# A change to a kernel

A Trainium2 kernel in raw Bass. Each change is traced through the code before it is run; then its result is given, and at the end why.

## The inputs

From the reference program:

~~~python
kernel_name = 'mk_flamingo_gated_d2_seqx_r8_b286d2'
~~~

The reference program's inputs, by name, type and shape:

~~~text
x: float32 [4, 256, 128]
ctx_512: float32 [4, 512, 64]
g_xattn: float32 [2]
g_ffn: float32 [2]
L0_xattn_Wk: float32 [128, 128]
L0_xattn_bk: float32 [128]
L0_xattn_Wq: float32 [128, 128]
L0_xattn_bq: float32 [128]
L0_xattn_Wv: float32 [128, 128]
L0_xattn_bv: float32 [128]
L0_xattn_Wck: float32 [64, 128]
L0_xattn_bck: float32 [128]
L0_xattn_Wcq: float32 [128, 128]
L0_xattn_bcq: float32 [128]
L0_xattn_Wcv: float32 [64, 128]
L0_xattn_bcv: float32 [128]
L0_xattn_Wp: float32 [128, 128]
L0_xattn_bp: float32 [128]
L0_ffn_gate_w: float32 [8, 128]
L0_ffn_wi_gate: float32 [8, 512, 128]
L0_ffn_wi_up: float32 [8, 512, 128]
L0_ffn_wo: float32 [8, 128, 512]
L1_xattn_Wq: float32 [128, 128]
L1_xattn_bq: float32 [128]
L1_xattn_Wk: float32 [64, 128]
L1_xattn_bk: float32 [128]
L1_xattn_Wv: float32 [64, 128]
L1_xattn_bv: float32 [128]
L1_ffn_Wg: float32 [8, 128]
L1_ffn_bg: float32 [8]
L1_ffn_w1: float32 [8, 256, 128]
L1_ffn_w2: float32 [8, 128, 128]
~~~

## The kernel

This version passes the check below. Parts that the changes do not touch are left out, as marked.

~~~python
from contextlib import ExitStack
import concourse.bass as bass
from concourse import mybir
F32 = mybir.dt.float32
BF16 = mybir.dt.bfloat16
U32 = mybir.dt.uint32
ALU = mybir.AluOpType
ACT = mybir.ActivationFunctionType
AX = mybir.AxisListType
P = 128
BANK = 512
EPS = 1e-5
CAPACITY_FACTOR = 1.25
NEG = -1.0e30
Q_PART = (0, 0, 0, 1, 1, 2)
K_PART = (0, 1, 2, 0, 1, 0)
B_Q, B_CQ, B_K = range(3)
def flamingo_gated_kernel(nc, a, out):
    B, S, D = a["x"].shape
    SC, DC = a["ctx_512"].shape[1:]
    H = 16
    HD = D // H
    SCALE = float(HD) ** -0.5
    NT = B * S // P
    QT = S // P
    NC = B * SC // P
    CT = SC // P
    TOK = B * S
    E = a["L0_ffn_gate_w"].shape[0]
    NF0 = a["L0_ffn_wi_gate"].shape[1] // P
    NF1 = a["L1_ffn_w1"].shape[1] // 2 // P
# ... lines 32 to 46 stand in the diff
            return ctx.enter_context(nc.sbuf_tensor(name, shape, dt))
        def sem(name):
            return ctx.enter_context(nc.semaphore(name))
# ... lines 50 to 73 left out
        ident = sb("ident", [P, P])
        ident_b = sb("ident_b", [P, P], BF16)
        mask_b = sb("mask_b", [P, P], BF16)
        upto_b = sb("upto_b", [P, P], BF16)
        ones_b = sb("ones_b", [P, KW], BF16)
        iota_e = sb("iota_e", [P, E])
        half_neg = sb("half_neg", [P, NT])
# ... lines 81 to 87 left out
        h_t = sb("h_t", [P, TOK])
        c_t = sb("c_t", [DC + 1, NC * P])
# ... lines 90 to 107 stand in the diff
        nmax_p = sb("nmax_p", [P, 2, QT, 2 * PAR, 3, PAIR // 2], BF16)
        nmax_t = sb("nmax_t", [2 * PAR * 3 * PAIR // 2, 2, S], BF16)
        o_sb = sb("o_sb", [P, 2, 2 * QT, QUAD, HA])
        o_rec = sb("o_rec", [P, 2, 2 * QT, QUAD])
        o_n = sb("o_n", [P, 2, 2 * QT, QUAD, HD])
# ... lines 113 to 121 left out
        w_top = sb("w_top", [P, 2, NT])
        pick = sb("pick", [P, 2, NT, E])
# ... lines 124 to 136 stand in the diff
        assert 0 < ST_ROWS[2] <= P and SLOTS % 64 == 0
        ZROWS = E * SLOTS
        rows_in = nc.dram_tensor("rows_in", [ZROWS, D + 1], F32, kind="Internal").ap()
        rows_back = nc.dram_tensor("rows_back", [2 * TOK, D], F32, kind="Internal").ap()
# ... lines 141 to 144 left out
        slot = sb("slot", [P, 2, NT])
# ... lines 146 to 148 left out
        back_f = sb("back_f", [P, E, 3])
        back_at = sb("back_at", [P, E, 3], U32)
# ... lines 151 to 162 stand in the diff
        p1 = qk[:, :, 0:SC]
        p1_t = qk_r[:, :, 0:SC]
# ... lines 165 to 167 left out
        psum = ctx.enter_context(nc.psum_tensor("psum", [P, 8 * BANK], F32))
        def bank(i, n=1):
            return psum[:, i * BANK:(i + n) * BANK]
        in_x = sem("in_x")
        in_ctx = sem("in_ctx")
# ... lines 173 to 180 stand in the diff
        rstd_in = [sem(f"rstd_in{i}") for i in range(4)]
        h_in = [sem(f"h_in{i}") for i in range(4)]
        job_done = sem("job_done")
        job_act = sem("job_act")
        high_act = sem("high_act")
        rest_in = sem("rest_in")
# ... lines 187 to 193 stand in the diff
        mrow_in = [sem(f"mrow_in{n}") for n in range(2 * B)]
        s2_full = sem("s2_full")
        p_in = sem("p_in")
        masked = sem("masked")
        pv_done = sem("pv_done")
# ... lines 199 to 205 stand in the diff
        yt_full = sem("yt_full")
        yt_act = sem("yt_act")
# ... lines 208 to 221 left out
        zeroed = sem("zeroed")
# ... lines 223 to 254 left out
        def linker(eng, s):
            count = [0]
            def link(ins):
                count[0] += 1
                ins.then_inc(s, 1)
                eng.wait_ge(s, count[0])
# ... lines 261 to 270 left out
        def wait_taken(eng, j):
            eng.wait_ge(job_act, taken_count(j))
        NPART = 2 * B
        PP = PAIR // 2
        def units_of(part):
            first = PP * (part % 2)
            u = [("cross", part, t, pair) for t in range(QT) for pair in range(first, first + PP)]
            u += [("late", part, 1, g) for g in range(first // 2, (first + PP) // 2)]
            return u + [("early", part, 0, first // 4)]
        TURN_LAG = 2
        N1 = len(units_of(0))
        pass1 = []
        for n in range(NPART):
# ... lines 284 to 286 left out
            pass1 += u
        pass1.append(("turn", NPART - 1))
# ... lines 289 to 297 stand in the diff
        def k_cols(kind):
            return kind * S
        NHT = TOK // BANK
        TPH = BANK // P
        def expert_weights(e):
            return [a["L0_ffn_wi_gate"][e].rearrange("(n f) d -> f n d", f=P),
# ... lines 304 to 312 stand in the diff
        KV1_BANK = [2, 3, 4, 5] * 2
        N_IN_LATE = 11
        N_IN_W = 14
        UNITS1 = [(s, e) for s in range(NHT) for e in range(E)]
        CHOOSE_AFTER, WEIGH_AFTER = 2, 3
        HALF_AFTER = 1
        DN_BANK = [6, 7, 1, 0]
# ... lines 320 to 351 stand in the diff
                count[0] += 1
            def load_late():
# ... lines 354 to 359 left out
                load(b1_row[:, :], a["L1_xattn_bq"].unsqueeze(0))
                for w, n in ((w1_k, "k"), (w1_v, "v")):
# ... lines 362 to 394 stand in the diff
                        for m, w in enumerate(expert_weights(e)):
                            sp.dma_start(raw[:, e, m, :, :], w).then_inc(raw_in[e], 16)
            sp.wait_ge(put_out, 16 * 2 * NT)
            for e in range(E):
                first = e * SLOTS
                sp.dma_start(xs[:, e, 0:2, :], rows_in[first:first + 2 * P, :].rearrange("(p t) d -> p t d", t=2))\
                    .then_inc(xs_in[e], 16)
                sp.dma_start(xs[0:ST_ROWS[2], e, 2, :], rows_in[first + 2 * P:first + SLOTS, :]).then_inc(xs_in[e], 16)
            w1 = a["L1_ffn_w1"].rearrange("e (m p) d -> m p e d", m=2)
            raw1_of = [w1[0], w1[1], a["L1_ffn_w2"].rearrange("e d f -> d e f")]
            for e in range(E):
                if e + NRAW < E:
                    sp.wait_ge(tr_full[0], 3 * (e + 1))
                    for m, w in enumerate(expert_weights(e + NRAW)):
                        sp.dma_start(raw[:, e % NRAW, m, :, :], w).then_inc(raw_in[e % NRAW], 16)
                    if 1 <= e <= 3:
                        sp.dma_start(raw1[:, :, e - 1, :], raw1_of[e - 1]).then_inc(raw1_in, 16)
                if e == E - 1:
                    for i in range(2):
                        sp.wait_ge(eo_out[i], 16 * 3 * (E // 2))
                    back = rows_back.rearrange("(k t p) d -> k p t d", k=2, p=P)
                    for s in range(NHT):
                        half = slice(s * TPH, (s + 1) * TPH)
                        for k in range(2):
                            sp.dma_start(got[:, k, half, :], back[k, :, half, :]).then_inc(got_in[s], 16)
            out_v = out.rearrange("b (t p) d -> p (b t) d", p=P)
            for s in range(NHT):
                sp.wait_ge(x4_in, s + 1)
                sp.dma_start(out_v[:, s * TPH:(s + 1) * TPH, :], x_sb[:, s * TPH:(s + 1) * TPH, :]).then_inc(stored, 16)
            sp.wait_ge(stored, 16 * NHT)
        @block.gpsimd
        def _(pool):
            link = linker(pool, pool_step)
            made = [0]
            def const(ins):
# ... lines 430 to 449 stand in the diff
                    pool.wait_ge(stats_in[i], (s + 1) * TPH)
                    link(pool.tensor_scalar(ln_rstd[:, half], ln_mv[:, half, 1], EPS, None, ALU.add))
                    pool.tensor_tensor(ln_rstd[:, half], ln_rstd[:, half], half_neg[:, half],
                                       ALU.pow).then_inc(rstd_in[i], 1)
            rstd(0)
            link(pool.memset(mask_b[:, :], 0.0))
            const(pool.affine_select(out=mask_b[:, :], in_=mask_b[:, :], pattern=[[-1, P]], compare_op=ALU.is_ge,
                                     fill=NEG, base=0, channel_multiplier=1))
            const(pool.affine_select(out=upto_b[:, :], in_=ones_b[:, 0:P], pattern=[[1, P]], compare_op=ALU.is_ge,
                                     fill=0.0, base=0, channel_multiplier=-1))
            const(pool.iota(iota_e[:, :], pattern=[[1, E]], base=0, channel_multiplier=0,
                            allow_small_or_imprecise_dtypes=True))
            const(pool.iota(h_rows[:, :, D], pattern=[[P, NT]], base=1, channel_multiplier=1,
# ... lines 463 to 465 left out
            const(pool.iota(rank_off[:, 2:3], pattern=[[1, 1]], base=2 * P, channel_multiplier=1,
                            allow_small_or_imprecise_dtypes=True))
            link(pool.tensor_scalar(rank_off[:, :], rank_off[:, :], CAPACITY - 0.5, float(TOK), ALU.is_ge, ALU.mult))
            const(pool.tensor_scalar(rank_off[:, :], rank_off[:, :], -1.0, None, ALU.add))
# ... lines 470 to 482 stand in the diff
                pool.wait_ge(parts_in, SPLIT_DVE)
                pool.tensor_tensor(qk_r[:, b % 2, :], qk[:, b % 2, :], parts[:, b, 0, :],
                                   ALU.subtract).then_inc(rest_in, 1)
            for b in range(SPLIT_DVE, B):
                pool.wait_ge(mid_in, b - SPLIT_DVE + 1)
                pool.tensor_tensor(parts[:, b, 2, :], qk_r[:, b % 2, :], parts[:, b, 1, :],
                                   ALU.subtract).then_inc(parts_in, 1)
            def normalise(n):
# ... lines 491 to 495 left out
                b, at = n // (H // QUAD), n % (H // QUAD) * QUAD * HD
                pool.tensor_tensor(y_sb[:, QT * b:QT * (b + 1), at:at + QUAD * HD],
                                   o_n[:, n % 2, 0:QT].rearrange("p t h d -> p t (h d)"),
                                   o_n[:, n % 2, QT:2 * QT].rearrange("p t h d -> p t (h d)"),
                                   ALU.add).then_inc(y_in, 1)
            def add_bias():
# ... lines 502 to 504 left out
                pool.tensor_tensor(x1_sb[:, :, :], x_sb[:, :, :], bp_g[:, :].unsqueeze(1).to_broadcast([P, NT, D]),
                                   ALU.add).then_inc(xb_in, 1)
# ... lines 507 to 514 stand in the diff
                    normalise(head // QUAD - 3)
            normalise(NHEAD // QUAD - 3)
            normalise(NHEAD // QUAD - 2)
            normalise(NHEAD // QUAD - 1)
            rstd(1)
            pool.wait_ge(zeroed, 16 * N_ZERO)
# ... lines 521 to 539 left out
        def _(act):
            link = linker(act, act_step)
            count = [0]
            def load(dst, src):
                act.dma_start(dst, src).then_inc(in_w, 16)
# ... lines 545 to 559 left out
            act.wait_ge(in_w, 16 * N_IN_W)
            act.activation(tanh_g[:, :], gates[:, :], ACT.Tanh).then_inc(tanh_in, 1)
            for j, (kind, i, engine) in enumerate(jobs):
# ... lines 563 to 567 left out
                src, dst = bank(j % 8), qk[:, i % 2, :]
                if kind == "ct":
                    act.activation(c_t[0:DC, i * BANK:(i + 1) * BANK], src[0:DC, :], ACT.Copy).then_inc(job_act, 1)
                elif kind == "xt":
                    act.activation(h_t[:, i * BANK:(i + 1) * BANK], src, ACT.Copy).then_inc(job_act, 1)
                elif kind == "bias":
                    act.activation(b_col[:, :], src[:, 0:3], ACT.Copy).then_inc(job_act, 1)
# ... lines 575 to 582 left out
                elif kind == "v":
                    act.activation(v_aug[:, QT * i:QT * (i + 1), :, 0:HD],
                                   src[:, 0:QT * D].rearrange("p (t h d) -> p t h d", t=QT, h=H),
                                   ACT.Copy).then_inc(job_act, 1)
                elif kind == "cv":
                    act.activation(v_aug[:, NT + CT * i:NT + CT * (i + 1), :, 0:HD],
                                   src.rearrange("p (t h d) -> p t h d", t=CT, h=H), ACT.Copy).then_inc(job_act, 1)
                else:
                    act.activation(dst[:, QW + S:XW], src[:, :], ACT.Copy).then_inc(job_act, 1)
                    if i >= SPLIT_DVE:
                        act.wait_ge(job_act, taken_count(j))
                        act.activation(parts[:, i, 0, :], dst, ACT.Copy).then_inc(high_act, 1)
            for b in range(SPLIT_DVE, B):
                act.wait_ge(rest_in, b + 1)
                act.activation(parts[:, b, 1, :], qk_r[:, b % 2, :], ACT.Copy).then_inc(mid_in, 1)
            def take_values(n):
                act.wait_ge(pv_done, n + 1)
                if n >= 1:
                    act.wait_ge(o_full, n)
                act.activation(ot_sb[:, :], bank(O_BANK), ACT.Copy).then_inc(ot_in, 1)
            act.wait_ge(parts_in, B)
            parts_under = {}
# ... lines 605 to 624 stand in the diff
                act.wait_ge(ht_full[i], 1)
                act.activation(h_t[:, 0:BANK], bank(0), ACT.Copy).then_inc(ht_act[i], 1)
            def weigh(layer):
                act.wait_ge(gap_in[layer], 1)
                act.activation(e_gap[:, :], gap[:, :], ACT.Exp).then_inc(e_gap_in[layer], 1)
            def take_weights(e, j):
# ... lines 631 to 634 left out
                act.activation(w_t[:, e % 2, j, :], bank(k % 2), ACT.Copy).then_inc(wt_in[0], 1)
            def routed_experts():
                def take_down(e):
# ... lines 638 to 641 left out
                    act.activation(eo[0:ST_ROWS[2], e % 2, 2], bank(6)[0:ST_ROWS[2], 2 * D:3 * D],
                                   ACT.Copy).then_inc(dn_taken[0], 1)
# ... lines 644 to 656 left out
            def dense_experts():
                take_ht(3)
                act.activation(table[:, :], half_neg[:, 0:1], ACT.Silu)
                for i in range(len(UNITS1)):
# ... lines 661 to 663 left out
                    act.activation(sg[:, i % 2, :], bank(2 + 2 * (i % 2)), ACT.Silu).then_inc(sg_in[1], 1)
# ... lines 665 to 670 left out
            for j in range(2 * B):
                act.wait_ge(kv1_full, j + 1)
                src = bank(KV1_BANK[j])
                if j < B:
                    act.activation(k1_t[:, j * BANK:(j + 1) * BANK], src, ACT.Copy).then_inc(kv1_act, 1)
                else:
                    dst = v1[:, CT * (j - B):CT * (j - B + 1), :]
                    act.activation(dst, src.rearrange("p (t d) -> p t d", t=CT), ACT.Copy).then_inc(kv1_act, 1)
            routed_experts()
            act.activation(table[:, :], half_neg[:, 0:1], ACT.Exp)
            for e in range(E):
                act.wait_ge(tr_full[1], e + 1)
                act.activation(w1_t[:, e], bank(e % 2)[:, 0:3 * P].rearrange("p (m f) -> p m f", m=3),
                               ACT.Copy).then_inc(wt_in[1], 1)
# ... lines 685 to 697 left out
        def _(dve):
            link = linker(dve, dve_step)
            def permute_weights():
                dve.wait_ge(in_w, 16 * N_IN_W)
# ... lines 702 to 714 left out
            def normalise(i, s, x):
                dve.wait_ge(rstd_in[i], s + 1)
# ... lines 717 to 723 stand in the diff
            permute_weights()
            for s in range(NHT):
                normalise(0, s, x_sb)
            def split(b, first, end, last):
                cols = slice(first, end)
                link(dve.tensor_copy(parts[:, b, 0, cols], qk[:, b, cols]))
                ins = dve.tensor_tensor(qk_r[:, b, cols], qk[:, b, cols], parts[:, b, 0, cols], ALU.subtract)
# ... lines 731 to 735 left out
                link(dve.tensor_copy(parts[:, b, 1, cols], qk_r[:, b, cols]))
                ins = dve.tensor_tensor(parts[:, b, 2, cols], qk_r[:, b, cols], parts[:, b, 1, cols], ALU.subtract)
                if last:
                    ins.then_inc(parts_in, 1)
            dve.wait_ge(job_act, taken_count(job_at("ck", 0)))
# ... lines 741 to 747 stand in the diff
            def split_max(n):
                dve.wait_ge(s1_free, split_after[n] + 1)
                whole = nmax[:, n % 2].rearrange("p t k (r q) -> p t (k r) q", q=PP)
                part = [nmax_p[:, n % 2, :, :, i, :] for i in range(3)]
                link(dve.tensor_copy(part[0], whole))
# ... lines 753 to 770 stand in the diff
                src = bank(2 * (i % 2), 2)
                if u[0] == "turn":
                    if u[1] >= 2:
                        dve.wait_ge(mrow_in[u[1] - 2], 16 * 2 * PAR)
                    dve.tensor_copy(nmax_t[:, u[1] % 2, :],
                                    src[0:2 * PAR * 3 * PP, 0:S // 2].bitcast(BF16)).then_inc(s1_free, 1)
                else:
                    kind, b, t, g = u
                    n = {"cross": 1, "late": 2, "early": 4}[kind]
                    g %= PP // n
                    dst = nmax[:, b % 2, t, int(kind == "cross"), :].rearrange("p (r q) -> p r q", r=PAR)
                    dve.tensor_reduce(dst[:, :, n * g:n * (g + 1)],
                                      src.rearrange("p (r q k) -> p r q k", r=PAR, q=n),
                                      AX.X, ALU.max, negate=True).then_inc(s1_free, 1)
                    if i == split_after[b]:
                        split_max(b)
# ... lines 787 to 793 stand in the diff
            dve.tensor_copy(gw_t[:, :, :], bank(4)[:, 0:2 * E].rearrange("p (l e) -> p l e", l=2))
            dve.tensor_copy(b1_col[:, :], bank(4)[:, 2 * E:2 * E + 1]).then_inc(gw_in, 1)
            dve.wait_ge(xb_in, 1)
            for s in range(NHT):
                half = x1_sb[:, s * TPH:(s + 1) * TPH, :].rearrange("p t d -> p (t d)")
                dve.wait_ge(proj_full, s + 1)
                dve.scalar_tensor_tensor(out=half, in0=bank(2 + s), scalar=tanh_g[:, 0:1], in1=half,
                                         op0=ALU.mult, op1=ALU.add).then_inc(x1_in, 1)
            def take_ht(i):
                dve.wait_ge(ht_full[i], 2)
                dve.tensor_copy(h_t[:, BANK:TOK], bank(1)).then_inc(ht_dve[i], 1)
            def choose(layer):
                dve.wait_ge(lg_full[layer], 1)
                src = bank(LG_BANK[layer])[:, 0:NT * E].rearrange("p (t e) -> p t e", t=NT)
# ... lines 808 to 856 left out
            def ways_back():
                for e in range(E):
                    dve.wait_ge(xs_in[e], 16 * 2)
                for rows, tiles in ((slice(0, P), slice(0, 2)), (slice(0, ST_ROWS[2]), slice(2, NST))):
# ... lines 861 to 866 left out
                    dve.tensor_copy(back_at[rows, :, tiles], f).then_inc(back_in, 1)
            def routed_experts():
# ... lines 869 to 872 left out
                for e in range(E):
                    for f in range(NF0):
# ... lines 875 to 878 left out
                        dve.tensor_tensor(hh[:, e % 2, f, 0:SLOTS], bank(3 + 2 * (i % 2))[:, 0:SLOTS],
                                          sg[:, i % 2, 0:SLOTS], ALU.mult).then_inc(hh_in[0], 1)
# ... lines 881 to 897 left out
            def dense_experts():
                def take_down(n):
# ... lines 900 to 903 left out
                    for t in range(TPH):
                        src, dst = bank(DN_BANK[n % 4])[:, t * P:(t + 1) * P], acc[:, s * TPH + t, :]
# ... lines 906 to 912 left out
                    if e == E - 1:
                        dve.wait_ge(dn_taken[1], n + 1)
                        half = slice(s * TPH, (s + 1) * TPH)
                        whole = "p t d -> p (t d)"
# ... lines 917 to 974 left out
            add_values(NT - 1)
            dense_experts()
        @block.tensor
        def _(pe):
            pe.wait_ge(consts, 4)
            for j, (kind, i, engine) in enumerate(jobs):
                if j >= 8:
                    wait_taken(pe, j - 8)
                dst = bank(j % 8)
                if kind == "xt":
                    for t in range(4 * i, 4 * i + 4):
                        pe.wait_ge(h_in[0], t + 1)
                        ins = pe.transpose(dst[:, (t % 4) * P:(t % 4 + 1) * P], h_sb[:, t, :], ident[:, :])
                elif kind == "ct":
                    pe.wait_ge(in_ctx, 16)
                    for t in range(4 * i, 4 * i + 4):
                        ins = pe.transpose(dst[0:DC, (t % 4) * P:(t % 4 + 1) * P], c_sb[:, t, :], ident[:, :])
                elif kind == "bias":
                    pe.wait_ge(in_w, 16 * N_IN_W)
# ... lines 994 to 1021 left out
                                        start=True, stop=True)
# ... lines 1023 to 1032 stand in the diff
                    pe.wait_ge(s1_free, i - 1)
                first = 2 * (i % 2)
                if u[0] == "turn":
                    pe.wait_ge(split_in, u[1] + 1)
                    for t in range(QT):
                        dst = bank(first)[0:2 * PAR * 3 * PP, t * P // 2:(t + 1) * P // 2].bitcast(BF16)
                        src = nmax_p[:, u[1] % 2, t].rearrange("p k c q -> p (k c q)")
                        ins = pe.transpose(dst, src, ident_b[:, :])
                    ins.then_inc(s1_full, 1)
                    return
                kind, part, t, g = u
# ... lines 1044 to 1083 stand in the diff
                        pe.wait_ge(ot_in, n)
                    else:
# ... lines 1086 to 1101 stand in the diff
                if r == ROUNDS - 1:
# ... lines 1103 to 1132 stand in the diff
            pe.wait_ge(s1_free, len(pass1))
            for s in range(NHT):
                for t in range(TPH):
                    pe.wait_ge(y_in, H // QUAD * ((s * TPH + t) // QT + 1))
                    ins = pe.transpose(bank(s)[:, t * P:(t + 1) * P], y_sb[:, s * TPH + t, :], ident[:, :])
# ... lines 1138 to 1169 left out
            def routed_experts():
# ... lines 1171 to 1178 left out
                def go_down(e):
                    pe.wait_ge(wt_in[0], 3 * (e + 1))
                    pe.wait_ge(hh_in[0], NF0 * (e + 1))
# ... lines 1182 to 1265 left out
            pe.wait_ge(kv1_act, 2 * B)
# ... lines 1267 to 1276 left out
            pe.wait_ge(kv1_act, 2 * B)
# ... lines 1278 to 1317 left out
def kernel(**inputs):
# ... lines 1319 to 1324 left out
    for name in _INS:
        arr = _np.ascontiguousarray(inputs[name])
        arrays[f"in_{name}_dram"] = arr
        aps[name] = nc.dram_tensor(f"in_{name}_dram", arr.shape, _mybir.dt.from_np(arr.dtype),
                                   kind="ExternalInput").ap()
# ... lines 1330 to 1333 left out
~~~

## The check

Each version is built for the chip and then run in the instruction-level simulator with its race detector on. The run must end, and the outputs must be finite and agree with the reference within bounds. A version can fail by a data race, a semaphore race, a deadlock, NaN or inf, wrong values, a read of memory that it has not written, or a refusal by the build. The simulator fills memory that was never written with NaN and refuses most reads of bytes that still belong to an earlier tile.

## Change 1, to the kernel above

~~~diff
--- before.py
+++ after.py
@@ -32,15 +32,18 @@
     CAPACITY = max(int(TOK / E * CAPACITY_FACTOR), 1)
     assert D == P and QT == 2 and CT == 4 and NF1 == 1 and NF0 == 4 and E == 8 and HD == 8
     PAIR, PAR = H // 2, 2
-    ROWS = HD * len(Q_PART)
-    ROWS_M = ROWS + 3
+    NPROD = len(Q_PART)
+    GROUP = 64 // HD
+    M_ROW = NPROD
     QW = 2 * S
     KW = S + SC
     XW = QW + KW
     HA = HD + 1
     QUAD = 4
+    ZW = 4 * (D + 1)
     NPT = 2 * 3 * QUAD
-    RING = 3
+    P_BATCHES = 3
+    S2_BANK, S2_RING = 4, 3
     ctx = ExitStack()
     with ctx:
         def sb(name, shape, dt=F32):
@@ -90,18 +93,19 @@
         qk = sb("qk", [P, 2, XW])
         qk_r = sb("qk_r", [P, 2, XW])
         parts = sb("parts", [P, B, 3, XW], BF16)
-        qcat = sb("qcat", [P, RING, PAR, PAIR, QW], BF16)
-        kcat = sb("kcat", [P, RING, PAIR, KW], BF16)
+        qcat = sb("qcat", [P, B, PAIR, QW], BF16)
+        kcat = sb("kcat", [P, B, PAIR, KW], BF16)
+        zeros = sb("zeros", [P, ZW])
         v_aug = sb("v_aug", [P, NT + NC, H, HA])
-        N_P_PARTS = RING * 3 * XW // (2 * BANK)
+        N_P_PARTS = P_BATCHES * 3 * XW // (2 * BANK)
         N_P_MORE = NPT - 2 * (2 * XW // BANK) - N_P_PARTS
         p_more = sb("p_more", [P, N_P_MORE * BANK])
         p_slots = [x.rearrange("p (s n) -> p s n", n=BANK)[:, i, :]
                    for x, m in ((qk[:, :, :].rearrange("p s n -> p (s n)"), 2 * XW // BANK),
                                 (qk_r[:, :, :].rearrange("p s n -> p (s n)"), 2 * XW // BANK),
-                                (parts[:, 0:RING].rearrange("p b c n -> p (b c n)")[:, 0:N_P_PARTS * 2 * BANK]
-                                 .bitcast(F32), N_P_PARTS),
-                                (p_more[:, :], N_P_MORE)) for i in range(m)]
+                                (p_more[:, :], N_P_MORE),
+                                (parts[:, 0:P_BATCHES].rearrange("p b c n -> p (b c n)")[:, 0:N_P_PARTS * 2 * BANK]
+                                 .bitcast(F32), N_P_PARTS)) for i in range(m)]
         ot_sb = sb("ot_sb", [P, BANK])
         nmax = sb("nmax", [P, 2, QT, 2, H // 2])
         nmax_r = sb("nmax_r", [P, QT, 2 * PAR, PAIR // 2])
@@ -124,13 +128,13 @@
         pick_b = sb("pick_b", [P, 2, NT, E], BF16)
         comb = sb("comb", [P, NT, E])
         NRAW = 2
-        def q_place(slot, first, n):
-            return qcat[:, slot].rearrange("p a b n -> p (a b n)").bitcast(F32)[:, first:first + n]
+        def q_place(first, n):
+            return qcat[:, :].rearrange("p a b n -> p (a b n)").bitcast(F32)[:, first:first + n]
         def k_place(slot, first, n):
             return kcat[:, slot].rearrange("p b n -> p (b n)").bitcast(F32)[:, first:first + n]
         raw = k_place(1, 0, NRAW * 3 * NF0 * P).rearrange("p (s m n d) -> p s m n d", s=NRAW, m=3, n=NF0)
         w_t = k_place(2, 0, 2 * 3 * NF0 * P).rearrange("p (s m f) -> p s m f", s=2, m=3)
-        hh = q_place(0, 0, 2 * NF0 * BANK).rearrange("p (s f k) -> p s f k", s=2, f=NF0)
+        hh = q_place(0, 2 * NF0 * BANK).rearrange("p (s f k) -> p s f k", s=2, f=NF0)
         SLOTS = 2 * CAPACITY
         NST = 3
         ST_ROWS = (P, P, SLOTS - 2 * P)
@@ -151,12 +155,12 @@
         spare = parts[:, :, :, :].rearrange("p b c n -> p (b c n)").bitcast(F32)
         xs = spare[:, 0:E * 3 * (D + 1)].rearrange("p (e t d) -> p e t d", e=E, t=3)
         xs_t = p_more[:, 0:2 * SLOTS].rearrange("p (s k) -> p s k", s=2)
-        eo = q_place(1, NC * P + 2 * BANK, 2 * 3 * D).rearrange("p (s t d) -> p s t d", s=2, t=3)
-        got = q_place(2, NC * D, 2 * NT * D).rearrange("p (k t d) -> p k t d", k=2, t=NT)
-        k1_t = q_place(1, 0, NC * P)
-        sg = q_place(1, NC * P, 2 * BANK).rearrange("p (s k) -> p s k", s=2)
-        acc = q_place(1, NC * P + 2 * BANK, NT * D).rearrange("p (t d) -> p t d", t=NT)
-        v1 = q_place(2, 0, NC * D).rearrange("p (t d) -> p t d", t=NC)
+        eo = q_place(8 * BANK, 2 * 3 * D).rearrange("p (s t d) -> p s t d", s=2, t=3)
+        got = sb("got", [P, 2, NT, D])
+        k1_t = k_place(3, 0, NC * P)
+        sg = k_place(3, NC * P, 2 * BANK).rearrange("p (s k) -> p s k", s=2)
+        acc = q_place(8 * BANK, NT * D).rearrange("p (t d) -> p t d", t=NT)
+        v1 = q_place(8 * BANK + NT * D, NC * D).rearrange("p (t d) -> p t d", t=NC)
         q1_t = qk[:, :, SC:SC + BANK]
         raw1 = spare[:, E * 3 * (D + 1):E * 3 * (D + 1) + E * 3 * P].rearrange("p (e m d) -> p e m d", e=E, m=3)
         w1_t = k_place(0, 0, E * 3 * P).rearrange("p (e m f) -> p e m f", e=E, m=3)
@@ -173,8 +177,8 @@
         in_w = sem("in_w")
         in_late = sem("in_late")
         consts = sem("consts")
-        zero_in = [sem(f"zero_in{n}") for n in range(RING)]
-        ones_in = [sem(f"ones_in{n}") for n in range(RING)]
+        zero_in = sem("zero_in")
+        pad_in = [sem(f"pad_in{n}") for n in range(B)]
         perm_in = sem("perm_in")
         tanh_in = sem("tanh_in")
         stats_in = [sem(f"stats_in{i}") for i in range(4)]
@@ -187,7 +191,6 @@
         mid_in = sem("mid_in")
         parts_in = sem("parts_in")
         cat_in = [sem(f"cat_in{n}") for n in range(B)]
-        cat_pool = sem("cat_pool")
         s1_full = sem("s1_full")
         s1_free = sem("s1_free")
         split_in = sem("split_in")
@@ -199,7 +202,6 @@
         ot_in = sem("ot_in")
         o_full = sem("o_full")
         o_clear = sem("o_clear")
-        o_taken = sem("o_taken")
         rec_in = sem("rec_in")
         y_in = sem("y_in")
         xb_in = sem("xb_in")
@@ -289,9 +291,9 @@
         turn_at = {u[1]: i for i, u in enumerate(pass1) if u[0] == "turn"}
         split_after = {b: max(i for i, u in enumerate(pass1) if u[0] != "turn" and u[1] == b)
                        for b in range(NPART)}
-        LEAD = N1 + 10
-        def pass1_before(u):
-            return min(len(pass1), LEAD + -(-u * (N1 + 1) // (3 * H // 2)))
+        LEAD = N1 + 7
+        def pass1_before(step):
+            return min(len(pass1), LEAD + -(-step * (N1 + 1) // (3 * PP)))
         NHEAD = B * H
         def q_cols(kind):
             return kind * S
@@ -304,9 +306,9 @@
                     a["L0_ffn_wi_up"][e].rearrange("(n f) d -> f n d", f=P),
                     a["L0_ffn_wo"][e].rearrange("d (n f) -> d n f", f=P)]
         block = ctx.enter_context(nc.Block())
-        O_BANK, OT_BANK = 6, 7
+        O_BANK = 7
         TAKE_AT = 0
-        N_ZERO = 5
+        N_ZERO = 2
         FAR = 1.0e6
         N_CONSTS = 13
         DOWN_AFTER = 1
@@ -320,32 +322,45 @@
         def taken_after(i):
             return 0 if i < WEIGH_AFTER else min(i, 2 * (i - WEIGH_AFTER) + 1)
         LG_BANK = [6, 0]
-        def lay_out(eng, b, groups, laid):
-            for par, r in groups:
-                half = slice(64 * par, 64 * par + 64)
-                rows = slice(64 * par + HD * r, 64 * par + HD * (r + 1))
-                eng.dma_start(qcat[rows, b % RING, par], parts[half, b, Q_PART[r], 0:QW]).then_inc(laid, 16)
-                eng.dma_start(kcat[rows, b % RING], parts[half, b, K_PART[r], QW:XW]).then_inc(laid, 16)
-            if b >= RING:
+        def every(cat, b, r):
+            return cat[r:P:GROUP, b]
+        def lay_out(b):
+            for r in range(NPROD):
+                yield every(qcat, b, r), parts[:, b, Q_PART[r], 0:QW]
+                yield every(kcat, b, r), parts[:, b, K_PART[r], QW:XW]
+        SPLIT_DVE = 2
+        def wait_laid(eng, b):
+            eng.wait_ge(cat_in[b], 16 * 2 * NPROD)
+        NG = NHEAD // QUAD
+        STEPS = 3 * QUAD // 2
+        TURN_AT = 1
+        ROUNDS_AT = ((), (0, 1), (2,), (3,), (4,), (5,))
+        s2_place, ot_place = {}, {}
+        for step in range(STEPS * (NG + 1)):
+            if step < STEPS * NG:
                 for par in range(PAR):
-                    other = slice(64 * (1 - par), 64 * (1 - par) + 3)
-                    eng.dma_start(qcat[64 * par + ROWS:64 * par + ROWS_M, b % RING, par],
-                                  qcat[other, b % RING, par]).then_inc(laid, 16)
-        GROUPS = [(par, r) for par in range(PAR) for r in range(len(Q_PART))]
-        SPLIT_DVE = 2
-        N_POOL = 4
-        def wait_laid(eng, b):
-            if b == 0:
-                eng.wait_ge(cat_pool, 32 * N_POOL)
-            eng.wait_ge(cat_in[b], 32 * (len(GROUPS) - (N_POOL if b == 0 else 0)) + (16 * PAR if b >= RING else 0))
+                    s2_place[2 * step + par] = len(s2_place) + len(ot_place)
+            if step % STEPS == TURN_AT and step >= 2 * STEPS:
+                ot_place[step // STEPS - 2] = len(s2_place) + len(ot_place)
+        ot_place[NG - 1] = len(s2_place) + len(ot_place)
+        def s2_bank(place):
+            return bank(S2_BANK + place % S2_RING)
+        def unit_of(head, part):
+            return 6 * (head // 2) + 2 * part + head % 2
         @block.sync
         def _(sp):
             sp.dma_start(x_sb[:, :, :], a["x"].rearrange("b (t p) d -> p (b t) d", p=P)).then_inc(in_x, 16)
             sp.dma_start(c_sb[:, :, :], a["ctx_512"].rearrange("b (t p) d -> p (b t) d", p=P)).then_inc(in_ctx, 16)
-            def lay_out_first(b):
+            sp.wait_ge(zero_in, 2)
+            sp.wait_ge(in_w, 16 * N_IN_W)
+            for b in range(B):
+                for r in (M_ROW, M_ROW + 1):
+                    sp.dma_start(every(kcat, b, r), ones_b[:, :]).then_inc(pad_in[b], 16)
+                    sp.dma_start(every(qcat, b, r), zeros[:, 0:QW // 2].bitcast(BF16)).then_inc(pad_in[b], 16)
+            def lay_out_batch(b):
                 sp.wait_ge(parts_in, b + 1)
-                sp.wait_ge(zero_in[b], 2)
-                lay_out(sp, b, GROUPS[:len(GROUPS) - N_POOL] if b == 0 else GROUPS, cat_in[b])
+                for dst, src in lay_out(b):
+                    sp.dma_start(dst, src).then_inc(cat_in[b], 16)
             count = [0]
             def load(dst, src):
                 sp.dma_start(dst, src).then_inc(in_late, 16)
@@ -362,33 +377,27 @@
                     load(w[0:DC, :], a["L1_xattn_W" + n])
                     load(w[DC:DC + 1, :], a["L1_xattn_b" + n].unsqueeze(0))
                 assert count[0] == N_IN_LATE, count[0]
-            lay_out_first(0)
-            lay_out_first(1)
+            for b in range(3):
+                lay_out_batch(b)
             for n in range(NPART):
                 sp.wait_ge(s1_free, turn_at[n] + 1)
                 for kind in range(2):
                     for par in range(PAR):
                         r = 3 * PP * (PAR * kind + par)
-                        dst = qcat[64 * par + ROWS:64 * par + ROWS_M, n // 2 % RING, par]
+                        first = 64 * par + M_ROW
+                        dst = qcat[first:first + 2 * GROUP + 1:GROUP, n // 2]
+                        if n % 2 == 0 and kind == 0 and par == 0:
+                            sp.wait_ge(pad_in[n // 2], 16 * 4)
                         sp.dma_start(dst[:, PP * (n % 2):PP * (n % 2 + 1), kind * S:kind * S + S],
                                      nmax_t[r:r + 3 * PP, n % 2, :]).then_inc(mrow_in[n], 16)
                 if n == 0:
-                    lay_out_first(2)
+                    lay_out_batch(3)
                 if n == 1:
                     load_late()
-                    zeros = qcat[64:P, 0, 0].rearrange("p b n -> p (b n)").bitcast(F32)
-                    most = zeros.shape[1]
-                    for rows in (rows_in, rows_back):
-                        whole = rows.rearrange("r d -> (r d)")
-                        n_each = rows.shape[0] * rows.shape[1] // 64
-                        for first in range(0, n_each, most):
-                            m = min(most, n_each - first)
-                            sp.dma_start(whole[64 * first:64 * (first + m)].rearrange("(p m) -> p m", p=64),
-                                         zeros[:, 0:m]).then_inc(zeroed, 16)
-                if n == 2:
-                    sp.wait_ge(s2_full, 3 * H)
-                    sp.wait_ge(parts_in, B)
-                    lay_out(sp, B - 1, GROUPS, cat_in[B - 1])
+                    for rows, w in ((rows_in, ZW), (rows_back, 4 * D)):
+                        n_each = rows.shape[0] * rows.shape[1] // P // w
+                        sp.dma_start(rows.rearrange("r d -> (r d)").rearrange("(p m w) -> p m w", p=P, w=w),
+                                     zeros[:, 0:w].unsqueeze(1).to_broadcast([P, n_each, w])).then_inc(zeroed, 16)
                 if n == 4:
                     sp.wait_ge(s2_full, 3 * H * 2)
                     for e in range(NRAW):
@@ -430,20 +439,13 @@
                 made[0] += 1
                 ins.then_inc(consts, 1)
                 pool.wait_ge(consts, made[0])
-            const(pool.memset(ones_b[:, :], 1.0))
+            pool.memset(ones_b[:, :], 1.0).then_inc(zero_in, 1)
+            const(pool.memset(half_neg[:, :], -0.5))
             link(pool.memset(ident[:, :], 0.0))
             link(pool.affine_select(out=ident[:, :], in_=ident[:, :], pattern=[[-1, P]], compare_op=ALU.not_equal,
                                     fill=1.0, base=0, channel_multiplier=1))
-            const(pool.memset(half_neg[:, :], -0.5))
             const(pool.memset(c_t[DC:DC + 1, :], 1.0))
             const(pool.tensor_copy(ident_b[:, :], ident[:, :]))
-            def lay_ones(slot):
-                pool.wait_ge(zero_in[slot], 2)
-                for par in range(PAR):
-                    r = 64 * par + ROWS
-                    pool.dma_start(kcat[r:r + 3, slot], ones_b[0:3 * PAIR, :]).then_inc(ones_in[slot], 16)
-            pool.memset(kcat[:, 0], 0.0).then_inc(zero_in[0], 1)
-            lay_ones(0)
             def rstd(i):
                 for s in range(NHT):
                     half = slice(s * TPH, (s + 1) * TPH)
@@ -470,13 +472,6 @@
             for k in range(2):
                 const(pool.memset(slot_base[:, k, :], float(k * CAPACITY - 1)))
             const(pool.memset(v_aug[:, :, :, HD:HA], 1.0))
-            pool.memset(kcat[:, 1], 0.0).then_inc(zero_in[1], 1)
-            pool.wait_ge(parts_in, 1)
-            lay_out(pool, 0, GROUPS[len(GROUPS) - N_POOL:], cat_pool)
-            pool.memset(qcat[:, 2], 0.0).then_inc(zero_in[2], 1)
-            pool.memset(kcat[:, 2], 0.0).then_inc(zero_in[2], 1)
-            for slot in range(1, RING):
-                lay_ones(slot)
             for b in range(SPLIT_DVE, B):
                 pool.wait_ge(high_act, b - SPLIT_DVE + 1)
                 pool.wait_ge(rest_in, b)
@@ -507,8 +502,8 @@
             for head in range(NHEAD):
                 if head == 5 * QUAD:
                     add_bias()
-                pool.wait_ge(p_in, 3 * head + 1)
-                diag = p_slots[(3 * head) % NPT].rearrange("p (c q) -> p c q", q=P)[:, 0:3:2, :]
+                pool.wait_ge(p_in, s2_place[unit_of(head, 0)] + 1)
+                diag = p_slots[unit_of(head, 0) % NPT].rearrange("p (c q) -> p c q", q=P)[:, 0:3:2, :]
                 pool.affine_select(out=diag, in_=diag, pattern=[[0, 2], [1, P]], compare_op=ALU.is_ge, fill=0.0,
                                    base=0, channel_multiplier=-1).then_inc(masked, 1)
                 if head % QUAD == QUAD - 1 and head >= 3 * QUAD:
@@ -605,20 +600,31 @@
             for i in range(N_P_PARTS):
                 for n in range(i * 2 * BANK // (3 * XW), ((i + 1) * 2 * BANK - 1) // (3 * XW) + 1):
                     if n not in parts_under.values():
-                        parts_under[2 * (2 * XW // BANK) + i] = n
+                        parts_under[NPT - N_P_PARTS + i] = n
+            def take_sums(n):
+                act.wait_ge(o_full, n + 1)
+                if n >= 2:
+                    act.wait_ge(y_in, n - 1)
+                act.activation(o_sb[:, n % 2], s2_bank(ot_place[n]).rearrange("p (k h c) -> p k h c", k=2 * QT, h=QUAD)
+                               [:, :, :, 0:HA], ACT.Copy).then_inc(p_in, 1)
             for u in range(3 * NHEAD):
-                head, w = u // 3, (S + P if u % 3 == 0 else BANK)
+                head, w = 2 * (u // 6) + u % 2, (S + P if u % 6 < 2 else BANK)
                 if u in parts_under:
                     wait_laid(act, parts_under[u])
                 act.wait_ge(s2_full, u + 1)
                 if u >= NPT and u % (3 * QUAD) == 0:
                     act.wait_ge(pv_done, u // (3 * QUAD) - 1)
-                act.activation(p_slots[u % NPT][:, 0:w], bank(4 + u % 2)[:, 0:w], ACT.Exp,
+                act.activation(p_slots[u % NPT][:, 0:w], s2_bank(s2_place[u])[:, 0:w], ACT.Exp,
                                scale=SCALE).then_inc(p_in, 1)
-                if u % (3 * QUAD) == TAKE_AT and u >= 2 * 3 * QUAD:
-                    take_values(u // (3 * QUAD) - 2)
-            take_values(NHEAD // QUAD - 2)
-            take_values(NHEAD // QUAD - 1)
+                n, k = u // (3 * QUAD), u % (3 * QUAD)
+                if k == TAKE_AT and n >= 2:
+                    take_values(n - 2)
+                if k == 2 * TURN_AT + 1 and n >= 2:
+                    take_sums(n - 2)
+            take_values(NG - 2)
+            take_sums(NG - 2)
+            take_values(NG - 1)
+            take_sums(NG - 1)
             act.wait_ge(yt_full, 1)
             act.activation(y_t[:, 0:BANK], bank(0), ACT.Copy).then_inc(yt_act, 1)
             def take_ht(i):
@@ -717,7 +723,7 @@
                 for t in halves(s):
                     dve.tensor_scalar(h_sb[:, t, :], x[:, t, :], ln_mv[:, t, 0:1], ln_rstd[:, t:t + 1],
                                       ALU.subtract, ALU.mult).then_inc(h_in[i], 1)
-            dve.memset(qcat[:, 0], 0.0).then_inc(zero_in[0], 1)
+            dve.memset(zeros[:, :], 0.0).then_inc(zero_in, 1)
             dve.wait_ge(in_x, 16)
             for s in range(NHT):
                 statistics(0, s, x_sb)
@@ -741,7 +747,6 @@
             split(0, QW + S, XW, False)
             dve.wait_ge(job_act, taken_count(job_at("k", 0)))
             split(0, 0, QW + S, True)
-            dve.memset(qcat[:, 1], 0.0).then_inc(zero_in[1], 1)
             for b in range(1, SPLIT_DVE):
                 dve.wait_ge(job_act, taken_count(job_at("ck", b)))
                 split(b, 0, XW, True)
@@ -753,18 +758,13 @@
                 link(dve.tensor_tensor(nmax_r[:, :, :, :], whole, part[0], ALU.subtract))
                 link(dve.tensor_copy(part[1], nmax_r[:, :, :, :]))
                 dve.tensor_tensor(part[2], nmax_r[:, :, :, :], part[1], ALU.subtract).then_inc(split_in, 1)
-            def take_sums(n):
-                dve.wait_ge(o_full, n + 1)
-                if n >= 2:
-                    dve.wait_ge(y_in, n - 1)
-                dve.tensor_copy(o_sb[:, n % 2], bank(OT_BANK).rearrange("p (k h c) -> p k h c", k=2 * QT, h=QUAD)
-                                [:, :, :, 0:HA]).then_inc(o_taken, 1)
-                dve.wait_ge(o_taken, n + 1)
+            def divide(n):
+                dve.wait_ge(p_in, ot_place[n] + 1)
                 dve.reciprocal(o_rec[:, n % 2].rearrange("p k h -> p (k h)"),
                                o_sb[:, n % 2].rearrange("p k h d -> p (k h) d")[:, :, HD]).then_inc(rec_in, 1)
             sums_after = {}
             for n in range(NHEAD // QUAD):
-                at = min(pass1_before(3 * QUAD * (n + 2) + 3) + 1, len(pass1) - 1)
+                at = min(pass1_before(STEPS * (n + 2) + TURN_AT) + 1, len(pass1) - 1)
                 sums_after.setdefault(at, []).append(n)
             for i, u in enumerate(pass1):
                 dve.wait_ge(s1_full, i + 1)
@@ -787,7 +787,7 @@
                 if i == 1:
                     dve.memset(bank(O_BANK), 0.0).then_inc(o_clear, 1)
                 for n in sums_after.get(i, ()):
-                    take_sums(n)
+                    divide(n)
             dve.wait_ge(yt_full, 2)
             dve.tensor_copy(y_t[:, BANK:TOK], bank(1)).then_inc(yt_dve, 1)
             dve.wait_ge(gw_full, 1)
@@ -1023,10 +1023,6 @@
                 ins.then_inc(job_done, 1)
             for j in range(len(jobs) - 8, len(jobs)):
                 wait_taken(pe, j)
-            def masked_scores(dst, q, k, width):
-                pe.matmul(dst, q, k, start=True, stop=False, skip_group_check=True)
-                return pe.matmul(dst[:, width - P:width], ident_b[:, :], mask_b[:, :], start=False, stop=True,
-                                 skip_group_check=True)
             def pass1_unit(i):
                 u = pass1[i]
                 if i >= 2:
@@ -1044,40 +1040,50 @@
                 b = part // 2
                 if kind == "cross" and t == 0 and g == 0:
                     wait_laid(pe, b)
-                    if b < RING:
-                        pe.wait_ge(ones_in[b], 16 * PAR)
-                for par in range(PAR):
-                    q, k = qcat[:, b % RING, par], kcat[:, b % RING]
-                    dst = bank(first + par)
-                    if kind == "cross":
-                        ins = pe.matmul(dst, q[:, g, S + t * P:S + (t + 1) * P], k[:, g, S:KW],
-                                        start=True, stop=True)
-                    elif kind == "late":
-                        for n in range(2):
-                            ins = masked_scores(dst[:, n * S:(n + 1) * S], q[:, 2 * g + n, P:S],
-                                                k[:, 2 * g + n, 0:S], S)
-                    else:
-                        for n in range(4):
-                            ins = masked_scores(dst[:, n * P:(n + 1) * P], q[:, 4 * g + n, 0:P],
-                                                k[:, 4 * g + n, 0:P], P)
+                    pe.wait_ge(pad_in[b], 16 * 4)
+                heads = {"cross": 1, "late": 2, "early": 4}[kind]
+                if kind != "cross":
+                    for par in range(PAR):
+                        dst, w = bank(first + par), BANK // heads
+                        for n in range(heads):
+                            pe.matmul(dst[:, (n + 1) * w - P:(n + 1) * w], ident_b[:, :], mask_b[:, :],
+                                      start=(n == 0), stop=False, skip_group_check=True)
+                for n in range(heads):
+                    for par in range(PAR):
+                        half = slice(64 * par, 64 * par + 64)
+                        q, k = qcat[half, b, heads * g + n], kcat[half, b, heads * g + n]
+                        dst = bank(first + par)
+                        if kind == "cross":
+                            ins = pe.matmul(dst, q[:, S + t * P:S + (t + 1) * P], k[:, S:KW], start=True, stop=True)
+                        elif kind == "late":
+                            ins = pe.matmul(dst[:, n * S:(n + 1) * S], q[:, P:S], k[:, 0:S], start=False, stop=True,
+                                            skip_group_check=True)
+                        else:
+                            ins = pe.matmul(dst[:, n * P:(n + 1) * P], q[:, 0:P], k[:, 0:P], start=False, stop=True,
+                                            skip_group_check=True)
                 ins.then_inc(s1_full, 1)
-            def scores2(head, part):
-                b, h = head // H, head % H
-                u = 3 * head + part
-                if u >= 2:
-                    pe.wait_ge(p_in, u - 1)
-                if head % (H // 2) == 0 and part == 0:
-                    pe.wait_ge(mrow_in[head // (H // 2)], 16 * 2 * PAR)
-                dst, q, k = bank(4 + u % 2), qcat[:, b % RING, h % 2, h // 2, :], kcat[:, b % RING, h // 2, :]
-                if part == 0:
-                    pe.matmul(dst[:, 0:S], k[:, 0:P], q[:, 0:S], start=True, stop=True)
-                    ins = pe.matmul(dst[:, S:S + P], k[:, P:S], q[:, P:S], start=True, stop=True)
-                else:
-                    for c in range(2):
-                        key = S + (2 * (part - 1) + c) * P
-                        ins = pe.matmul(dst[:, c * S:(c + 1) * S], k[:, key:key + P], q[:, S:QW],
-                                        start=True, stop=True)
-                ins.then_inc(s2_full, 1)
+            def scores2(step):
+                pair, part = step // 3, step % 3
+                b, g = pair // PAIR, pair % PAIR
+                place = s2_place[2 * step + 1]
+                if place >= S2_RING:
+                    pe.wait_ge(p_in, place - S2_RING + 1)
+                if g % PP == 0 and part == 0:
+                    pe.wait_ge(mrow_in[pair // PP], 16 * 2 * PAR)
+                for c in range(2):
+                    for par in range(PAR):
+                        half = slice(64 * par, 64 * par + 64)
+                        dst, q, k = s2_bank(s2_place[2 * step + par]), qcat[half, b, g], kcat[half, b, g]
+                        if part > 0:
+                            key = S + (2 * (part - 1) + c) * P
+                            ins = pe.matmul(dst[:, c * S:(c + 1) * S], k[:, key:key + P], q[:, S:QW],
+                                            start=True, stop=True)
+                        elif c == 0:
+                            ins = pe.matmul(dst[:, 0:S], k[:, 0:P], q[:, 0:S], start=True, stop=True)
+                        else:
+                            ins = pe.matmul(dst[:, S:S + P], k[:, P:S], q[:, P:S], start=True, stop=True)
+                        if c == 1:
+                            ins.then_inc(s2_full, 1)
             def values(n, r):
                 if r == 0:
                     if n >= 1:
@@ -1086,16 +1092,16 @@
                         pe.wait_ge(o_clear, 1)
                     pe.wait_ge(masked, QUAD * (n + 1))
                 if r == 2:
-                    pe.wait_ge(p_in, 3 * QUAD * (n + 1))
+                    pe.wait_ge(p_in, s2_place[3 * QUAD * (n + 1) - 1] + 1)
                 for j in range(QUAD):
                     head = QUAD * n + j
                     b, h = head // H, head % H
                     if r < 2:
-                        p = p_slots[(3 * head) % NPT][:, (0 if r == 0 else S):(S if r == 0 else S + P)]
+                        p = p_slots[unit_of(head, 0) % NPT][:, (0 if r == 0 else S):(S if r == 0 else S + P)]
                         cols, v = slice(r * P, S), QT * b + r
                     else:
                         c = r - 2
-                        p = p_slots[(3 * head + 1 + c // 2) % NPT][:, (c % 2) * S:(c % 2 + 1) * S]
+                        p = p_slots[unit_of(head, 1 + c // 2) % NPT][:, (c % 2) * S:(c % 2 + 1) * S]
                         cols, v = slice(S, 2 * S), NT + CT * b + c
                     ins = pe.matmul(bank(O_BANK)[32 * j:32 * j + HA, cols], v_aug[:, v, h, :], p,
                                     start=r in (0, 2), stop=r in (1, ROUNDS - 1), skip_group_check=True)
@@ -1103,30 +1109,30 @@
                     ins.then_inc(pv_done, 1)
             def turn_values(n):
                 pe.wait_ge(ot_in, n + 1)
-                if n >= 1:
-                    pe.wait_ge(o_taken, n)
+                if ot_place[n] >= S2_RING:
+                    pe.wait_ge(p_in, ot_place[n] - S2_RING + 1)
+                dst = s2_bank(ot_place[n])
                 for k in range(2 * QT):
-                    ins = pe.transpose(bank(OT_BANK)[:, k * P:(k + 1) * P], ot_sb[:, k * P:(k + 1) * P], ident[:, :])
+                    ins = pe.transpose(dst[:, k * P:(k + 1) * P], ot_sb[:, k * P:(k + 1) * P], ident[:, :])
                 ins.then_inc(o_full, 1)
             ROUNDS = 2 + CT
-            ROUND_AT = (2, 4, 6, 8, 10, 11)
-            NG = NHEAD // QUAD
             pe.wait_ge(consts, N_CONSTS)
             done = 0
-            for u in range(3 * QUAD * (NG + 1)):
-                n, k = u // (3 * QUAD), u % (3 * QUAD)
-                while done < pass1_before(u):
+            for step in range(STEPS * (NG + 1)):
+                n, k = step // STEPS, step % STEPS
+                while done < pass1_before(step):
                     pass1_unit(done)
                     done += 1
                 if n < NG:
-                    scores2(u // 3, u % 3)
-                if n >= 2 and k == 3:
+                    scores2(step)
+                if n >= 2 and k == TURN_AT:
                     turn_values(n - 2)
-                if n >= 1 and k in ROUND_AT:
-                    values(n - 1, ROUND_AT.index(k))
+                if n >= 1:
+                    for r in ROUNDS_AT[k]:
+                        values(n - 1, r)
             turn_values(NG - 1)
             pe.wait_ge(in_late, 16 * N_IN_LATE)
-            pe.wait_ge(p_in, 3 * NHEAD)
+            pe.wait_ge(p_in, ot_place[NG - 1] + 1)
             for layer in range(2):
                 pe.transpose(bank(4)[:, layer * E:(layer + 1) * E], gw_rows[:, layer, :], ident[0:E, 0:E])
             pe.transpose(bank(4)[:, 2 * E:2 * E + 1], b1_row[:, :], ident[0:1, 0:1]).then_inc(gw_full, 1)
~~~

### Trace

1. The hunks in order.
 - Constants: `RING`, `ROWS` go; `GROUP = 8`, `M_ROW = 6`, `ZW`, `S2_BANK, S2_RING = 4, 3` come.
 - Buffers: `qcat` and `kcat` take one slot per batch; `zeros` is new; `p_slots` is reordered; `got` has its own tensor; aliases `eo`, `k1_t`, `sg`, `acc`, `v1` move.
 - Semaphores: `zero_in` becomes one, `pad_in` is new, `cat_pool`, `ones_in`, `o_taken` go.
 - `pass1_before` counts steps; `O_BANK` 7; `N_ZERO` 2.
 - `lay_out`, `s2_place`, `ot_place`, `unit_of`; SP pads, lays out and zeroes DRAM.
 - Pool: `ones_b` leaves `const`; memsets and DMAs removed.
 - ACT: `take_sums` moves here; DVE keeps `divide`.
 - PE: half-row matmuls, mask first, ring of three banks, new rounds.

2. Shapes: `KV1_BANK` has 8 entries for 2B jobs, so B = 4; S = 256, SC = 512, QW = 512, KW = 768, XW = 1280. Per partition, `qcat` falls 49152 to 32768 bytes, `kcat` grows 36864 to 49152, `zeros` adds 2064, `got` 8192: net 6160 bytes. The total cannot be formed from the printed declarations.

3. Aliases. `q_place` holds 8192 floats: `hh` 0–4096, `acc` 4096–5120 (over `eo`, as formerly), `v1` 5120–7168. A `kcat` slot holds 3072 floats: `k1_t` 2048 plus `sg` 1024 fills slot 3 exactly; `raw`, `w_t`, `w1_t` are 3072 each. Slot 1 is loaded after `s2_full` 96, which is every unit of batches 0 and 1. The other writers follow PE work issued after all scores. They fit and are ordered.

4. Layout. Source row p goes to partition 8·(p//8)+r and pair p%8. With p = 64·par+8d+pair this is 64·par+8d+r, so each half holds one parity, and r = 0..5 never meets rows 6 and 7. Who writes rows 6 and 7 first? SP, from `ones_b` and `zeros`, after `zero_in` 2 (Pool's and DVE's memsets). Four DMAs give `pad_in[b]` 64, waited by PE and by SP before the maxima. The maxima use `first:first + 17:8`, three rows (6, 14, 22, plus 64), with source [12, S]. `kcat` rows 6 and 7 are one everywhere, so unwritten maxima rows add zero and written ones add the three parts. `cat_in` is 12·16 = 192, matching `16 * 2 * NPROD`.

5. Does a maximum overwrite columns pass 1 still reads? Part n writes only pairs 4·(n%2)..+4, after its own units were reduced; part n+1 reads the other pairs. Closed.

6. DRAM zeroing: capacity 160, SLOTS 320, 2560 rows. 2560·129/128/516 = 5 and 2048·128/128/512 = 4, both exact. Two DMAs match `N_ZERO`. A repeated source is legal by the Trainium skill's DMA page.

7. Constants count: `pe.wait_ge(consts, N_CONSTS)` needs 13 while one `const` was dropped. Printed ones now: `half_neg`, `c_t`, `ident_b`, `mask_b`, `upto_b`, `iota_e`, `h_rows`, `rank_off[:, 2:3]`, the `-1.0` op, two `slot_base`, `v_aug`: 12. Lines 463–465 are left out. 463 must finish the `h_rows` iota, leaving two lines that must write `rank_off[:, 0:2]`, which the next `link` reads whole. Its twin on `[:, 2:3]` is a two-line `const(pool.iota(...))`, so 13 is the likely sum; a `link` there would hang PE. Had the old sum been 14, the old wait of 13 was still safe, because `masked` comes after `v_aug` on Pool. The deciding line is not printed; this remains a risk.

8. Early waits: `pe.wait_ge(consts, 4)` now means through `mask_b`, after `rstd(0)`, which needs only DVE statistics. `ident` precedes it. `upto_b` reads `ones_b` after later Pool instructions were waited, and Pool's queue is FIFO with each core on its own partitions. Closed.

9. Ring order. Steps 0, 1, 2 give places 0–5. In group 2, units with k = 0..3 are followed by `ot_place[0]`, since TURN_AT is 1. ACT activates k = 0..3, then `take_sums` at k == 3, so `p_in` counts in place order. `scores2` waits place−2 of its second unit: place 5 waits for 3, so place 2 (same bank) is consumed, and place 4's predecessor 1 also. The turn waits likewise. Tail: `ot_place[NG-2]` at step 6·NG+1, then `NG-1`; ACT's closing calls match.

10. Cycles? In group n, PE issues step 0; ACT takes k = 0 and `take_values(n-2)`, whose `pv_done` came from round 5 of group n−1. PE step 1 then turns, and `values(n-1, 0)` waits `ot_in` n−1, which was just raised. `take_sums(n-2)` needs `y_in` n−3, hence `divide(n-4)`. N1 = 11, so `pass1_before(step)` = 18+step; `divide(n)` sits after unit 32+6n, issued two steps after its turn. Turn unit 12n+13 (95 for the last) is issued before step 12n reads `mrow_in[n]`. At the clamp DVE has freed the last unit already. No cycle appears.

11. Slots: `unit_of(head, part)` equals 2·step+par and ACT's `u % 6 < 2` is part 0. `parts` now backs slots 13–23; waits fall at u = 13, 16, 20 for batches 0, 1, 2. Reuse of group n−2's slots waits `pv_done` n−1. Closed.

12. PSUM. Banks: pass 1 0–3, scores and turns 4–6, values 7. The Trainium skill's PSUM page says a starting matmul clears the bank's bits over the quadrants written. Mask n = 0 starts over 128 partitions; later masks overwrite and set bits; products add where masked and overwrite elsewhere, which is right for both `late` and `early`. Within one unit or one step, different row tiles use different banks: `first + par`, or consecutive places; a bank that the ring reuses is ordered by the wait on `p_in`. `o_clear` covers bank 7's unused rows before ACT copies it.

13. `divide` overwrites `o_rec` without its own `y_in` wait; it waits `p_in` from the ACT copy that itself waited `y_in`. Ordered.

14. No printed line gives a certain fault. The riskiest new access is the reuse of banks 4–6 among scores and turned values, closed by `pe.wait_ge(p_in, place - S2_RING + 1)` and its twin in `turn_values`. The residual risks are the constants count (a hang) and SBUF space. A pass is expected.

Verdict before the run: it passes the check (chance of passing: 77 in 100).

### Result

The version deadlocked.

~~~text
DeadlockException: Deadlock detected!
simulate(): machine quiescent with 41 timeline(s) still parked — deadlock:
  core 0 I-112: parked on SemWait { wait: SyncWait { sync_type: semaphore, id: 135, ant_name: Some("s1_free"), wait_mode: sem_ge_imm, wait_value: Some(14), wait_reg: None }, receive_overhead_ns: 0 }
  core 0 I-1616: parked on SemWait { wait: SyncWait { sync_type: semaphore, id: 134, ant_name: Some("s1_full"), wait_mode: sem_ge_imm, wait_value: Some(1), wait_reg: None }, receive_overhead_ns: 7 }
  core 0 I-2589: parked on SemWait { wait: SyncWait { sync_type: semaphore, id: 104, ant_name: Some("consts"), wait_mode: sem_ge_imm, wait_value: Some(13), wait_reg: None }, receive_overhead_ns: 12 }
[cut]
~~~

## Trying a fix

Step 7 names this hang: the last printed message line, I-2589, is PE parked at `consts` 13, and with `ones_b` on `zero_in` Pool raises only the 12 increments printed. Both thresholds must drop by one, `N_CONSTS` to 12 and the early wait from 4 to 3, still covering `ident_b`.

~~~diff
--- before.py
+++ after.py
@@ -311,5 +311,5 @@
         N_ZERO = 2
         FAR = 1.0e6
-        N_CONSTS = 13
+        N_CONSTS = 12
         DOWN_AFTER = 1
         KV1_BANK = [2, 3, 4, 5] * 2
@@ -977,5 +977,5 @@
         @block.tensor
         def _(pe):
-            pe.wait_ge(consts, 4)
+            pe.wait_ge(consts, 3)
             for j, (kind, i, engine) in enumerate(jobs):
                 if j >= 8:
~~~

The twelfth increment belongs to the `v_aug` memset, the last constant, so PE is released once all constants exist. The third belongs to `ident_b`, after `ident` and `c_t`, as the old fourth did. The risks are a left-out wait on `consts` with a literal 13, and faults in pass 1, the ring of banks or the values, which the hang kept from running. The hidden code weighs more than the count. Chance of passing: 80 in 100.

The patched version passed the check.

The run confirms that `consts` reaches 12 and that no second fault stops the check; the patched version was not run on a chip. The patch cures the fault and gives up nothing of the change. "Both thresholds must drop by one" is false: PE's wait of 4 was reachable through `mask_b`, and no run tested the 3 alone. "Only the 12 increments printed" rested partly on left-out lines 463 to 465. An `assert made[0] == N_CONSTS` after `v_aug` would guard the count.

## Why change 1 failed

A wait above the total of all increments never ends, and this total is fixed when the code is written. The rule comes from the code and the message. What protected PE before the change was the increment of `const(pool.memset(ones_b[:, :], 1.0))`, which the change sends to another semaphore.

The early wait does not bear on the hang; lowering it only restores the release after `ident_b`. A chip would hang too: the Trainium skill's page on debugging hangs lists unsatisfiable semaphore waits as a cause (not run).

The trace in hindsight. Step 7 reached the right place and drew the wrong conclusion. It assumed that an unprinted initialiser of `rank_off[:, 0:2]` is a `const`, calling 13 "the likely sum".

The printed code pointed the other way. With `ones_b`, the old printed calls number exactly 13, the constant the passing kernel waits for, and the diff takes one away without touching `N_CONSTS`. The initialiser may equally be a `link`, which also waits before the next read. Step 7 even named that outcome.

Step 14 then ranked it as residual. Step 10's "No cycle appears" was beside the point, since PE never entered that loop.

Step 8 closed the `ones_b` read on Pool's order. Both operands start at partition 0, so each core reads what it wrote. The patched version keeps that read without a wait on `zero_in` and passes, so the check accepts it.

To carry over. When a change takes an increment away from a counted semaphore, recount the increments against every wait on it. If the old printed count equals the constant exactly, a constant left unchanged is the likeliest fault even where some lines are not printed, not a residual risk.
